# A change to a kernel

A Trainium2 kernel in raw Bass. Each change is traced through the code before it is run; then its result is given, and at the end why.

## The inputs

From the reference program:

~~~python
kernel_name = 'mk_flamingo_gated_d1_seqx_r4_b375f2'
~~~

The reference program's inputs, by name, type and shape:

~~~text
x: float32 [4, 512, 512]
ctx_1024: float32 [4, 512, 256]
g_xattn: float32 [1]
g_ffn: float32 [1]
L0_xattn_in_proj_w: float32 [512, 256]
L0_xattn_conv_w: float32 [512, 4]
L0_xattn_conv_b: float32 [512]
L0_xattn_x_proj_w: float32 [48, 512]
L0_xattn_dt_proj_w: float32 [512, 16]
L0_xattn_dt_proj_b: float32 [512]
L0_xattn_A_log: float32 [512, 16]
L0_xattn_D: float32 [512]
L0_ffn_W1: float32 [7, 512, 512]
L0_ffn_Wg: float32 [7, 512, 512]
L0_ffn_W2: float32 [7, 512, 512]
L0_ffn_Ws1: float32 [512, 512]
L0_ffn_Wsg: float32 [512, 512]
L0_ffn_Ws2: float32 [512, 512]
L0_ffn_gate_w: float32 [512, 7]
L0_ffn_gate_b: float32 [7]
L0_ffn_biases: float32 [7]
~~~

## The kernel

This version passes the check below. Parts that the changes do not touch are left out, as marked.

~~~python
from contextlib import ExitStack
import concourse.bass as bass
from concourse import mybir
F32 = mybir.dt.float32
F32R = mybir.dt.float32r
ALU = mybir.AluOpType
ACT = mybir.ActivationFunctionType
AX_X = mybir.AxisListType.X
P = 128
NAMES = ["x", "ctxT", "g_xattn", "g_ffn", "in_wT", "conv_w", "conv_b", "xproj_wT", "dt_wT", "dt_b", "A_log", "D",
         "W1", "Wg", "W2", "Ws1", "Wsg", "Ws2", "gate_w", "gate_b", "biases", "ident", "earlier"]
def gated_block(nc, t, out):
    NB, L, DI = t["x"].shape
    DM = t["ctxT"].shape[1]
    NE = t["W1"].shape[0]
    DS = t["A_log"].shape[1]
    DC = t["conv_w"].shape[1]
    DR = t["dt_wT"].shape[0]
    XP = DR + 2 * DS
    TOP_K = 3
    EPS = 1e-5
    T = DI // P
    KM = DM // P
    STEPS = NE + 1
# ... lines 25 to 28 left out
    split_dram = nc.dram_tensor("split_scratch", (STEPS, 3, P, T, 2 * DI), F32, kind="Internal").ap()
    with ExitStack() as ctx:
        def sb(name, shape, dt=F32):
            return ctx.enter_context(nc.sbuf_tensor(name, shape, dt))
        def sem(name):
            return ctx.enter_context(nc.semaphore(name))
        in_w = sb("in_w", [P, KM, DI])
        xproj_w = sb("xproj_w", [P, T, XP])
        dt_w = sb("dt_w", [DR, DI])
        conv_w = sb("conv_w", [P, T, DC])
# ... lines 39 to 49 stand in the diff
        gw_raw = sb("gw_raw", [P, T, NE])
        gw_hi = sb("gw_hi", [P, T, P], F32R)
# ... lines 52 to 54 left out
        ident = sb("ident", [P, P])
# ... lines 56 to 58 left out
        delta = sb("delta", [P, T, L])
        y_rows = sb("y_rows", [P, T, DI])
        z2 = sb("z2", [P, T, L])
        x1 = z2
        x_rows = delta
# ... lines 64 to 67 left out
        dA = [sb(f"dA{i}", [P, T, L]) for i in range(2)]
# ... lines 69 to 77 left out
        h_tmp = [sb(f"h_tmp{i}", [P, L]) for i in range(2)]
# ... lines 79 to 83 left out
        lmax = sb("lmax", [P, T])
        probs = sb("probs", [P, T, NE])
# ... lines 86 to 92 stand in the diff
        ps_h1 = [ctx.enter_context(nc.psum_tensor(f"ps_h1{i}", [P, L], F32)) for i in range(2)]
        ps_hg = ctx.enter_context(nc.psum_tensor("ps_hg", [P, L], F32))
        ps_y = [ctx.enter_context(nc.psum_tensor(f"ps_y{i}", [P, L], F32)) for i in range(3)]
        ps_mid = [ctx.enter_context(nc.psum_tensor(f"ps_mid{i}", [P, L], F32)) for i in range(2)] + [ps_y[2]]
        conv_ps = [ps_h1[0], ps_h1[1], ps_hg, ps_y[0]]
        first_y = conv_ps
# ... lines 99 to 101 left out
        setup_v = sem("setup_v")
        setup_a = sem("setup_a")
# ... lines 104 to 117 left out
        raw_ld1 = sem("raw_ld1")
        raw_ld2 = sem("raw_ld2")
# ... lines 120 to 126 stand in the diff
        ln_ready = sem("ln_ready")
        carry1 = sem("carry1")
# ... lines 129 to 131 left out
        du_ready = sem("du_ready")
        zstat = sem("zstat")
        zvar = sem("zvar")
# ... lines 135 to 141 stand in the diff
        scan_done = sem("scan_done")
        y_ready = sem("y_ready")
# ... lines 144 to 151 left out
        r_exp = sem("r_exp")
        coef_ready = sem("coef_ready")
# ... lines 154 to 160 stand in the diff
        y_done = sem("y_done")
        acc_done = sem("acc_done")
# ... lines 163 to 176 left out
        mid_read = [sem(f"mid_read{i}") for i in range(3)]
# ... lines 178 to 183 left out
        def some(count):
            return not (isinstance(count, int) and count <= 0)
# ... lines 186 to 193 left out
        def conv_in(m, et):
            return dA[0][:, et, :] if some(m) else conv_ps[et][:]
        def bcast(a, n):
            return a.rearrange("(a n) -> a n", a=1).broadcast_to([P, n])
        FRONT = ["xproj", "init0", "dt0", "init1", "dt1", "ccols", "dt2", "init2", "dt3", "init3", "z0", "z1", "z2", "z3"]
        FIRST_FRONT = ["xproj", "dt0", "dt1", "dt2", "dt3", "ccols", "z0", "z1", "z2", "z3"]
# ... lines 200 to 204 left out
        def mid(m, place):
            if not some(m):
                bank = FIRST_BANKS[place]
                return bank, FIRST_BANKS[:place].count(bank)
            return place % 2, 1 + place // 2 + MID_FIRST[place % 2] + MID_TURN // 2 * (m - 1)
        def taken(m, place):
            bank, before = mid(m, place)
            return mid_read[bank], before + 1
# ... lines 213 to 216 left out
        def front_place(m, name):
            return front_names(m).index(name)
# ... lines 219 to 223 left out
        def _(sp):
# ... lines 225 to 238 left out
            def load_xin(m):
                sp.wait_ge(scan_done, 2 * (DS * m - 1))
                sp.dma_start(dA[0][:], xin_dram[bass.ds(m, 1)].rearrange("a p t l -> p (a t) l")).then_inc(xin_ld, 16)
            def load_x(m):
                if some(m):
                    sp.wait_ge(scan_done, 2 * DS * m)
                sp.dma_start(dA[1][:], t["x"][bass.ds(m, 1)].rearrange("a (i p) d -> p (a i) d", p=P)).then_inc(xz_ld, 16)
# ... lines 246 to 248 left out
            def store_xd(m):
                sp.wait_ge(*taken(m, front_place(m, "xproj")))
# ... lines 251 to 282 left out
            def fetch_part(w, b, e, j):
# ... lines 284 to 290 left out
                sp.wait_ge(split_st[w][j], 16 * STEPS)
# ... lines 292 to 385 left out
            for i in range(T):
                sp.wait_ge(acc_done, T * (STEPS * NB - 1) + i + 1)
# ... lines 388 to 390 left out
        def _(pe):
# ... lines 392 to 417 left out
            def mid_free(bank, before):
                if some(before):
                    pe.wait_ge(mid_read[bank], before)
            def front(m, *names):
                for name in names:
                    bank, before = mid(m, front_place(m, name))
                    ps, kind, i = ps_mid[bank], name.rstrip("0123"), int(name[-1]) if name[-1] in "0123" else 0
                    mid_free(bank, before)
                    if kind == "xproj":
                        for et in range(T):
                            pe.wait_ge(u_ready, T * m + et + 1)
                            mm = pe.matmul(ps[0:XP, :], xproj_w[:, et, :], u[:, et, :], start=et == 0, stop=et == T - 1)
                    elif kind == "init":
                        for et in range(T):
                            mm = pe.matmul(ps[:, et * P:(et + 1) * P], u[:, et, i * P:(i + 1) * P], diag_D[:, et, :],
                                           start=True, stop=True)
                    elif kind == "dt":
                        pe.wait_ge(*taken(m, front_place(m, "xproj")))
                        mm = pe.matmul(ps[:], dt_w[:, i * P:(i + 1) * P], xdbl[0:DR, :], start=True, stop=True)
                    elif kind == "ccols":
                        pe.wait_ge(*taken(m, front_place(m, "xproj")))
                        for i in range(T):
                            mm = pe.matmul(ps[:, i * DS:(i + 1) * DS], xdbl[0:XP, i * P:(i + 1) * P],
                                           ident[0:XP, XP - DS:XP], start=True, stop=True)
                    else:
                        pe.wait_ge(zn_ready, T * (m + 1))
                        for et in range(T):
                            mm = pe.transpose(ps[:, et * P:(et + 1) * P], dA[1][:, et, i * P:(i + 1) * P], ident[:])
                    mm.then_inc(mid_done[bank], 1)
            def first_init(i):
                for et in range(T):
                    mm = pe.matmul(first_y[i][:, et * P:(et + 1) * P], u[:, et, i * P:(i + 1) * P], diag_D[:, et, :],
                                   start=et == 0, stop=False)
                mm.then_inc(init_done, 1)
            def first_add(n, i):
                pe.wait_ge(*taken(0, sum_place(0, n, i)))
                pe.matmul(first_y[i][:], ident[:], y_rows[:, i, :], start=False, stop=n == DS - 1).then_inc(first_sum, 1)
            def state_to_rows(m, n, i):
                bank, before = mid(m, sum_place(m, n, i))
                pe.wait_ge(scan_done, 2 * (DS * m + n + 1))
                mid_free(bank, before)
                for et in range(T):
                    mm = pe.transpose(ps_mid[bank][:, et * P:(et + 1) * P], st[n % 2][:, et, i * P:(i + 1) * P], ident[:])
                mm.then_inc(mid_done[bank], 1)
            def x2_to_columns(m):
                for i in range(T):
                    pe.wait_ge(x2_ready, T * m + i + 1)
                    if i < T // 2:
                        bank, before = mid(m, column_place(m, i))
                        ps, done = ps_mid[bank], mid_done[bank]
                        mid_free(bank, before)
# ... lines 469 to 475 stand in the diff
            def router_columns(b):
                bank, before = mid_router(b, 0)
                mid_free(bank, before)
                for k in range(T):
                    mm = three_passes(ps_mid[bank][:], [gw_hi[:, k, :], gw_lo[:, k, :]], [x_hi[:, k, :], x_lo[:, k, :]],
                                      ((0, 0), (0, 1), (1, 0)), k == 0, k == T - 1)
                mm.then_inc(mid_done[bank], 1)
            def router_rows(b):
                bank, before = mid_router(b, 1)
                pe.wait_ge(mid_read[0], mid_router(b, 0)[1] + 1)
                mid_free(bank, before)
                for i in range(T):
                    mm = pe.matmul(ps_mid[bank][:, i * 8:i * 8 + NE], logits_T[:, i * P:(i + 1) * P], ident[0:NE, 0:NE],
                                   start=True, stop=True)
                mm.then_inc(mid_done[bank], 1)
            def weights_ready(w, step, j):
                if isinstance(step, int) and step < STEPS:
# ... lines 493 to 495 left out
                else:
                    pe.wait_ge(split_ld[w][j], 16 * (step - STEPS + 1))
# ... lines 498 to 504 stand in the diff
                if j >= 1:
                    pe.wait_ge(h_made, T * step + j)
# ... lines 507 to 512 left out
            def down_high(step, tiles):
                for j in range(T):
                    pe.wait_ge(hh_ready, T * step + j + 1)
                    weights_ready(2, step, j)
                    for i in tiles:
                        three_passes(ps_y[i % 3][:], [h_hi[:, j, i * P:(i + 1) * P]], [half(2, j, 0), half(2, j, 1)],
                                     ((0, 0), (0, 1)), j == 0, False)
            def down_low(step, tiles):
                for i in tiles:
# ... lines 522 to 526 left out
            def step_(step, between=lambda g: None, before_down=None):
                for j in range(T):
                    up(step, j)
                    between(2 * j)
                    gate(step, j)
                    between(2 * j + 1)
                if some(step):
                    pe.wait_ge(acc_done, T * step)
                down_high(step, (0, 1))
                between(2 * T)
                down_low(step, (0, 1))
                between(2 * T + 1)
                down_high(step, (2,))
                down_low(step, (2,))
                between(2 * T + 2)
# ... lines 542 to 544 left out
                between(2 * T + 3)
            def shared_step(b, m=None):
                def between(g):
                    if g == 1:
                        router_columns(b)
                    if g == 3:
                        router_rows(b)
                    if m is not None:
                        front(m, *{5: ("xproj", "init0"), 6: ("dt0", "init1"), 7: ("dt1", "ccols"), 8: ("dt2", "init2"),
                                   9: ("dt3", "init3"), 10: ("z0", "z1")}.get(g, ()))
                pe.wait_ge(col_read, T // 2 * (b + 1))
                step_(STEPS * b, between)
            def state_sums(m, first):
                def between(g):
                    n = first + g // T
                    if 0 <= n < DS:
                        state_to_rows(m, n, g % T)
                    if first == DS - 1 and g == 2 * T + 2:
                        x2_to_columns(m)
                return between
            def batch(b, m):
                shared_step(b, m)
                step_(STEPS * b + 1, lambda g: front(m, *{4: ("z2",), 5: ("z3",)}.get(g, ())))
                for e in range(2, NE):
                    step_(STEPS * b + e, state_sums(m, 3 * (e - 2)))
                step_(STEPS * b + NE, state_sums(m, DS - 1))
            pe.wait_ge(setup_v, 1)
            keep_warm(WARM_START, ps_h1[0])
            pe.wait_ge(in_w_ld, 16)
            pe.wait_ge(ctx_ld, 16)
            for et in range(T):
                in_proj(0, et)
# ... lines 577 to 583 stand in the diff
            for i in range(T):
                first_init(i)
# ... lines 586 to 588 left out
            front(0, "z1", "z2", "z3")
            for et in range(AHEAD):
                in_proj(2, et)
            for n in range(DS):
# ... lines 593 to 603 left out
                first_add(n, 0)
                state_to_rows(0, n, 3)
# ... lines 606 to 612 stand in the diff
            with pe.Fori(1, NB - 1) as b:
                batch(b, b + 1)
            shared_step(NB - 1)
            with pe.Fori(1, STEPS) as e:
                step_(STEPS * (NB - 1) + e)
        @block.scalar
        def _(act):
            first = [
                (conv_w[:], t["conv_w"].rearrange("(t p) c -> p t c", p=P)),
                (conv_b[:], t["conv_b"]),
            ]
# ... lines 624 to 630 stand in the diff
            def front_conv(m, tiles=range(T)):
                if some(m):
                    act.wait_ge(bmul_done, 2 * DS * m)
                if some(m):
                    act.wait_ge(xin_ld, 16 * m)
                for et in tiles:
                    if not some(m):
# ... lines 638 to 659 stand in the diff
                bank, before = mid(m, front_place(m, f"init{i}"))
                act.wait_ge(mid_done[bank], before + 1)
                act.activation(y_rows[:, i, :], ps_mid[bank][:], ACT.Copy).then_inc(mid_read[bank], 1)
            def front_xd(m):
                bank, before = mid(m, front_place(m, "xproj"))
                act.wait_ge(mid_done[bank], before + 1)
                if some(m):
                    act.wait_ge(xd_st, 16 * m)
                act.activation(xdbl[:], ps_mid[bank][0:XP, :], ACT.Copy).then_inc(mid_read[bank], 1)
            def front_ccols(m):
                bank, before = mid(m, front_place(m, "ccols"))
                act.wait_ge(mid_done[bank], before + 1)
                ps = ps_mid[bank][:, 0:T * DS].rearrange("p (t n) -> p t n", t=T)
                act.activation(c_cols[:], ps, ACT.Copy).then_inc(mid_read[bank], 1)
            def front_dt(m, et):
                if et == 0:
                    act.wait_ge(u_ready, T * (m + 1))
                bank, before = mid(m, front_place(m, f"dt{et}"))
                act.wait_ge(mid_done[bank], before + 1)
                act.activation(dA[0][:, et, :], ps_mid[bank][:], ACT.Abs, bias=dt_b[:, et:et + 1]).then_inc(dt_read, 1)
                act.activation(delta[:, et, :], ps_mid[bank][:], ACT.Relu, bias=dt_b[:, et:et + 1]).then_inc(mid_read[bank], 1)
                act.wait_ge(dt_read, T * m + et + 1)
                act.activation(dA[0][:, et, :], dA[0][:, et, :], ACT.Exp, scale=-1.0).then_inc(e_ready, 1)
            def front_ln(m, tiles):
                if 0 in tiles:
                    if some(m):
                        act.wait_ge(xh_ready, T * m)
                for et in tiles:
                    act.wait_ge(e_ready, T * m + et + 1)
                    act.activation(st[0][:, et, :], dA[0][:, et, :], ACT.Ln, bias=ones[:, 0:1]).then_inc(ln_ready, 1)
            def decay(m, n, et):
# ... lines 691 to 693 left out
                if et % 2 == 0 and some(DS * m + n - 1):
                    act.wait_ge(scan_done, 2 * (DS * m + n - 2) + et // 2 + 1)
                act.activation(dA[odd][:, et, 1:L], delta[:, et, 1:L], ACT.Exp,
                               scale=neg_A[:, et, n:n + 1]).then_inc(da_ready, 1)
            def decays(m, first, last):
                for q in range(first, last):
                    if q < T * DS:
                        decay(m, q // T, q % T)
            def first_scale(n, i):
                bank, before = mid(0, sum_place(0, n, i))
# ... lines 704 to 706 left out
                act.activation(y_rows[:, i, :], ps_mid[bank][:], ACT.Copy, scale=c_cols[:, i, n:n + 1]).then_inc(mid_read[bank], 1)
            def stage(m, et):
                bank, q = stage_bank(m, et)[0], T * (m - 1) + et
                if q >= 2:
                    act.wait_ge(xin_st[et % 2], 16 * (q // 2))
                act.wait_ge(inproj_done, T * m + et + 1)
                act.activation(staged[et % 2], bank[:], ACT.Copy).then_inc(in_staged, 1)
                act.wait_ge(in_staged, q + 1)
                act.dma_start(xin_dram[m][:, et, :], staged[et % 2]).then_inc(xin_st[et % 2], 16)
            def x_high(m):
                for i in range(T):
                    if i < T // 2:
                        bank, before = mid(m, column_place(m, i))
                        act.wait_ge(mid_done[bank], before + 1)
                        ps = ps_mid[bank]
                    else:
                        act.wait_ge(col_done, T // 2 * m + i - T // 2 + 1)
                        ps = ps_h1[i % 2]
                    ps = ps[:].rearrange("p (k l) -> p k l", k=T)
                    act.activation(x_hi[:, :, i * P:(i + 1) * P], ps, ACT.Copy).then_inc(xh_ready, 1)
            def router_exp(b):
                act.wait_ge(r_sub, b + 1)
                act.activation(probs[:], logits[:], ACT.Exp).then_inc(r_exp, 1)
            def router_columns(b):
# ... lines 731 to 733 left out
                act.activation(logits_T[:], ps_mid[bank][0:NE, :], ACT.Copy).then_inc(mid_read[bank], 1)
            def router_rows(b):
                bank, before = mid_router(b, 1)
                act.wait_ge(mid_done[bank], before + 1)
                if some(b):
                    act.wait_ge(r_exp, b)
                ps = ps_mid[bank][:, 0:8 * T].rearrange("p (i e) -> p i e", e=8)[:, :, 0:NE]
                act.activation(logits[:], ps, ACT.Copy).then_inc(mid_read[bank], 1)
            def split_hi(step, w, name, j):
                act.wait_ge(raw_ld[w], 16 * (step + 1))
                if some(step):
                    act.wait_ge(split_st[w][j], 16 * step)
                sel = (slice(None), slice(None), slice(j * P, (j + 1) * P)) if w < 2 else (slice(None), j)
                act.activation(half(w, j, 0), w_raw[w][sel], ACT.Copy).then_inc(name, 1)
            def up(step, between=None, split=True, after=None):
                for j in range(T):
# ... lines 750 to 756 stand in the diff
                        between(j)
                    act.wait_ge(h_made, T * step + j + 1)
                    act.activation(h_hi[:, j, :], h_tmp[j % 2][:], ACT.Copy).then_inc(hh_ready, 1)
                    if split:
                        split_hi(step + 1, 1, wgh, j)
                    if after:
                        after(j)
            def split_down(step, tiles=range(T)):
                for j in tiles:
# ... lines 766 to 769 left out
            def first_round(step):
                return isinstance(step, int) and step < STEPS
            def shared_step(b, m=None):
                def between(j):
# ... lines 774 to 787 stand in the diff
                    if j == 2:
                        front_xd(m)
                        front_init(m, 0)
                    if j == 3:
                        front_dt(m, 1)
                        front_ccols(m)
                        for et in range(2, T):
# ... lines 795 to 819 stand in the diff
                    x_high(0)
                    front_conv(m)
                shared_step(b, m)
# ... lines 823 to 856 stand in the diff
                front_dt(0, et)
            front_ccols(0)
# ... lines 859 to 867 stand in the diff
            for n in range(DS):
                decays(0, T * (n + 2), T * (n + 2) + 2)
                for i in range(T):
                    first_scale(n, i)
                decays(0, T * (n + 2) + 2, T * (n + 3))
# ... lines 873 to 875 left out
                if n % 2 and q < 2 * T:
                    stage(2 + q // T, q % T)
            for b in range(NB - 1):
                batch(b, b + 1)
# ... lines 880 to 885 stand in the diff
        def _(dve):
            def front_conv(m, taps):
                for k in taps:
                    back_ = DC - 1 - k
                    for et in range(T):
# ... lines 891 to 894 left out
                        dve.scalar_tensor_tensor(out=u[:, et, back_:L], in0=conv_in(m, et)[:, 0:L - back_],
                                                 scalar=conv_w[:, et, k:k + 1], in1=u[:, et, back_:L],
                                                 op0=ALU.mult, op1=ALU.add).then_inc(conv_done, 1)
            def first_conv(et):
                for k in range(DC - 1):
# ... lines 900 to 902 left out
                    else:
                        dve.wait_ge(conv_done, (DC - 1) * et + k)
# ... lines 905 to 924 stand in the diff
                for i in range(T):
                    last = dve.bn_aggr(mv[:, i, :], bn[:, i, :])
                last.then_inc(mv_done, 1)
                dve.wait_ge(mv_done, 2 * m + (1 if stat_done is zstat else 2))
                dve.tensor_scalar(var_eps[:], mv[:, :, 1], EPS, None, ALU.add).then_inc(var_done, 1)
            def front_z_stats(m, tiles):
                dve.wait_ge(xz_ld, 16 * (m + 1))
                for i in tiles:
                    dve.bn_stats(bn[:, i, :], dA[1][:, i, :]).then_inc(zstat, 1)
            def front_zn(m):
                dve.wait_ge(zrstd, m + 1)
# ... lines 936 to 950 stand in the diff
            def front_carry(m, tiles):
                for et in tiles:
                    dve.wait_ge(e_ready, T * m + et + 1)
                    dve.tensor_scalar(st[1][:, et, :], dA[0][:, et, :], 1.0, None, ALU.add).then_inc(carry1, 1)
                for et in tiles:
                    dve.wait_ge(carry1, T * m + et + 1)
                    dve.scalar_tensor_tensor(out=st[1][:, et, :], in0=st[1][:, et, :], scalar=-1.0, in1=dA[0][:, et, :],
                                             op0=ALU.add, op1=ALU.subtract).then_inc(carry2, 1)
                for et in tiles:
                    dve.wait_ge(carry2, T * m + et + 1)
                    dve.wait_ge(*taken(m, front_place(m, f"dt{et}")))
                    dve.tensor_tensor(delta[:, et, :], delta[:, et, :], st[1][:, et, :], ALU.subtract).then_inc(carry3, 1)
            def front_delta(m):
                for et in range(T):
                    dve.wait_ge(ln_ready, T * m + et + 1)
                    dve.wait_ge(carry3, T * m + et + 1)
                    dve.tensor_tensor(delta[:, et, :], delta[:, et, :], st[0][:, et, :], ALU.add).then_inc(delta_ready, 1)
                front_zero(m, 0)
            def front_du(m):
                dve.wait_ge(delta_ready, T * (m + 1))
                if some(m):
                    dve.wait_ge(*taken(m, front_place(m, "init3")))
# ... lines 973 to 980 stand in the diff
                if h == 0:
                    dve.wait_ge(bc_ld[odd], 16 * (DS // RING * m + n // RING + 1))
                    dve.wait_ge(du_ready, m + 1)
                dve.tensor_tensor(st[odd][:, two], u[:, two],
                                  b_all[odd][:].rearrange("p (a l) -> p a l", a=1).broadcast_to([P, 2, L]),
                                  ALU.mult).then_inc(bmul_done, 1)
            def scan(m, n, h):
# ... lines 988 to 990 left out
                flat = [v[odd][:, 2 * h:2 * h + 2].rearrange("p t l -> p (t l)") for v in (dA, st)]
                dve.tensor_tensor_scan(flat[1], flat[0], flat[1], 0.0, ALU.mult, ALU.add).then_inc(scan_done, 1)
            def sum_rows(m, n, i):
                bank, before = mid(m, sum_place(m, n, i))
                dve.wait_ge(mid_done[bank], before + 1)
                dve.scalar_tensor_tensor(out=y_rows[:, i, :], in0=ps_mid[bank][:], scalar=c_cols[:, i, n:n + 1],
                                         in1=y_rows[:, i, :], op0=ALU.mult, op1=ALU.add).then_inc(mid_read[bank], 1)
            def slot(m, n, r):
# ... lines 999 to 1003 left out
                if n < DS:
# ... lines 1005 to 1018 stand in the diff
                for i in tiles:
                    dve.wait_ge(y_ready, T * m + i + 1)
                    dve.tensor_tensor(x1[:, i, :], y_rows[:, i, :], x_rows[:, i, :], ALU.add).then_inc(x1_ready, 1)
                for i in tiles:
                    dve.wait_ge(x1_ready, T * m + i + 1)
                    dve.bn_stats(bn[:, i, :], x1[:, i, :]).then_inc(x2stat, 1)
            def make_x2(m):
                dve.wait_ge(x2rstd, m + 1)
                for i in range(T):
                    dve.tensor_scalar(st[0][:, i, :], x1[:, i, :], mv[:, i, 0:1], rstd[:, i:i + 1],
                                      ALU.subtract, ALU.mult).then_inc(x2_ready, 1)
            def x_low(m):
                for i in range(T):
                    if i < T // 2:
                        bank, before = mid(m, column_place(m, i))
                        ps, read = ps_mid[bank], mid_read[bank]
                    else:
                        ps, read = ps_h1[i % 2], col_read
# ... lines 1037 to 1040 left out
            def router(m, part):
                links = 12
                first = 6
                done = [first if part else 0]
                def link(ins):
                    done[0] += 1
                    ins.then_inc(r_chain, 1)
                    dve.wait_ge(r_chain, links * m + done[0])
                def over(v):
                    return v.rearrange("p (t a) -> p t a", a=1).broadcast_to([P, T, NE])
                gb = gate_b[:].rearrange("p (a e) -> p a e", a=1).broadcast_to([P, T, NE])
                bb = biases[:].rearrange("p (a e) -> p a e", a=1).broadcast_to([P, T, NE])
                if part == 0:
                    dve.wait_ge(mid_read[1], mid_router(m, 1)[1] + 1)
                    link(dve.tensor_tensor(logits[:], logits[:], gb, ALU.add))
                    link(dve.tensor_reduce(lmax[:], logits[:], AX_X, ALU.max))
                    dve.tensor_tensor(logits[:], logits[:], over(lmax[:]), ALU.subtract).then_inc(r_sub, 1)
                    dve.wait_ge(r_exp, m + 1)
                    link(dve.tensor_reduce(psum_[:], probs[:], AX_X, ALU.add))
                    link(dve.reciprocal(psum_[:], psum_[:]))
                    link(dve.tensor_tensor(probs[:], probs[:], over(psum_[:]), ALU.mult))
                    link(dve.tensor_tensor(biased[:], probs[:], bb, ALU.add))
                    assert done[0] == first
                    return
                mine = biased[:].rearrange("p t (e a) -> p t e a", a=1).broadcast_to([P, T, NE, NE])
                other = biased[:].rearrange("p t (a e) -> p t a e", a=1).broadcast_to([P, T, NE, NE])
                tie = earlier[:].rearrange("p (a e) f -> p a e f", a=1).broadcast_to([P, T, NE, NE])
                for i in range(T):
                    dve.tensor_tensor(eq[:, i], other[:, i], mine[:, i], ALU.is_equal)
                    last = dve.tensor_tensor(gt[:, i], other[:, i], mine[:, i], ALU.is_gt)
                link(last)
                for i in range(T):
                    last = dve.tensor_tensor(eq[:, i], eq[:, i], tie[:, i], ALU.mult)
                link(last)
                link(dve.tensor_tensor(gt, gt, eq, ALU.add))
                link(dve.tensor_reduce(rank[:], gt, AX_X, ALU.add))
                link(dve.scalar_tensor_tensor(out=coef[:], in0=rank[:], scalar=float(TOP_K), in1=probs[:],
                                              op0=ALU.is_lt, op1=ALU.mult))
# ... lines 1079 to 1085 stand in the diff
            def step_(step, e, between=lambda p: None):
# ... lines 1087 to 1104 stand in the diff
                between(2 * T)
                add_out(0)
                between(2 * T + 1)
                add_out(1)
                between(2 * T + 2)
                add_out(2)
                between(2 * T + 3)
                add_out(3)
            dve.memset(ones[:], 1.0)
            dve.memset(gw_hi[:].bitcast(F32), 0.0)
            dve.memset(gw_lo[:].bitcast(F32), 0.0)
            dve.memset(minus_half[:], -0.5).then_inc(setup_v, 1)
# ... lines 1117 to 1142 stand in the diff
            front_delta(0)
# ... lines 1144 to 1152 stand in the diff
                if n >= 2:
                    bank, before = mid(0, sum_place(0, n - 2, T - 1))
# ... lines 1155 to 1165 left out
            def batch(b, m):
                if b == 0:
                    x_low(0)
                def shared(p):
                    late = 2 if b == 0 else 0
                    if late and p < late:
# ... lines 1172 to 1185 stand in the diff
                        front_carry(m, (2, 3))
                    if p == 11:
# ... lines 1188 to 1201 stand in the diff
                def last(p):
                    slot(m, DS + p // T, p % T) if p <= T else None
# ... lines 1204 to 1217 left out
                step_(STEPS * b, None, shared)
                step_(STEPS * b + 1, 0, first_routed)
                for e in range(2, NE):
                    step_(STEPS * b + e, e - 1, lambda p: slot(m, 3 * (e - 2) + 1 + p // T, p % T))
                step_(STEPS * b + NE, NE - 1, last)
# ... lines 1223 to 1226 left out
            step_(STEPS * (NB - 1), None)
            router(NB - 1, 0)
            router(NB - 1, 1)
            with dve.Fori(0, NE) as e:
                step_(STEPS * (NB - 1) + e + 1, e)
        @block.gpsimd
        def _(pool):
# ... lines 1234 to 1241 left out
            def h_low(step, j):
                pool.wait_ge(hh_ready, T * step + j + 1)
                pool.tensor_tensor(h_lo[:, j, :], h_tmp[j % 2][:], h_hi[:, j, :].bitcast(F32),
# ... lines 1245 to 1277 left out
            pool.wait_ge(setup_v, 1)
# ... lines 1279 to 1310 left out
~~~

## The check

Each version is built for the chip and then run in the instruction-level simulator with its race detector on. The run must end, and the outputs must be finite and agree with the reference within bounds. A version can fail by a data race, a semaphore race, a deadlock, NaN or inf, wrong values, a read of memory that it has not written, or a refusal by the build. The simulator fills memory that was never written with NaN and refuses most reads of bytes that still belong to an earlier tile.

## Change 1, to the kernel above

~~~diff
--- before.py
+++ after.py
@@ -39,11 +39,10 @@
         conv_b = sb("conv_b", [P, T])
         dt_b = sb("dt_b", [P, T])
         neg_A = sb("neg_A", [P, T, DS])
-        half_D = sb("half_D", [P, T])
+        D_col = sb("D_col", [P, T])
         gates = sb("gates", [P, 2])
         gate_tanh = sb("gate_tanh", [P, 2])
-        half_tgf = sb("half_tgf", [P, 1])
-        half_tgx = sb("half_tgx", [P, 1])
+        tgx, tgf = gate_tanh[:, 0:1], gate_tanh[:, 1:2]
         diag_D = sb("diag_D", [P, T, P])
         ones = sb("ones", [P, 1])
         minus_half = sb("minus_half", [P, T])
@@ -86,7 +85,7 @@
         psum_ = sb("psum_", [P, T])
         biased = sb("biased", [P, T, NE])
         pause = sb("pause", [P, 1])
-        first_act = sb("first_act", [P, 1])
+        table_out = sb("table_out", [P, 1])
         rank = sb("rank", [P, T, NE])
         coef = sb("coef", [P, T, NE])
         next_ctxT = acc[:, 0:KM]
@@ -120,7 +119,7 @@
         inproj_done = sem("inproj_done")
         tap0_done = sem("tap0_done")
         conv_done = sem("conv_done")
-        ut_done = sem("ut_done")
+        table_in = sem("table_in")
         u_ready = sem("u_ready")
         dt_read = sem("dt_read")
         e_ready = sem("e_ready")
@@ -135,7 +134,6 @@
         mv_done = sem("mv_done")
         zrstd = sem("zrstd")
         zn_ready = sem("zn_ready")
-        zt_ready = sem("zt_ready")
         zero_done = sem("zero_done")
         da_ready = sem("da_ready")
         bmul_done = sem("bmul_done")
@@ -154,7 +152,6 @@
         h1_done = sem("h1_done")
         hg_done = sem("hg_done")
         t_done = sem("t_done")
-        m_done = sem("m_done")
         h_made = sem("h_made")
         hh_ready = sem("hh_ready")
         hl_ready = sem("hl_ready")
@@ -469,7 +466,7 @@
                     else:
                         ps, done = ps_h1[i % 2], col_done
                         if some(m):
-                            pe.wait_ge(m_done, T * STEPS * m)
+                            pe.wait_ge(t_done, T * STEPS * m)
                     for k in range(T):
                         mm = pe.transpose(ps[:, k * P:(k + 1) * P], st[0][:, i, k * P:(k + 1) * P], ident[:])
                     mm.then_inc(done, 1)
@@ -498,7 +495,7 @@
             def up(step, j):
                 weights_ready(0, step, j)
                 if j >= 2:
-                    pe.wait_ge(m_done, T * step + j - 1)
+                    pe.wait_ge(t_done, T * step + j - 1)
                 product(ps_h1[j % 2], 0, j).then_inc(h1_done, 1)
             def gate(step, j):
                 weights_ready(1, step, j)
@@ -577,7 +574,6 @@
             for et in range(2):
                 in_proj(1, et)
             pe.wait_ge(const_ld, 16 * NCONST)
-            pe.wait_ge(setup_v, 2)
             keep_warm(WARM_CONV, ps_mid[0])
             front(0, "xproj", "dt0", "dt1", "dt2", "dt3", "ccols")
             pe.wait_ge(setup_a, 2 + T)
@@ -606,7 +602,7 @@
                 for i in range(1, T):
                     first_add(n, i)
             pe.wait_ge(in_staged, T * (NB - 1))
-            pe.wait_ge(setup_v, 8)
+            pe.wait_ge(setup_v, 4)
             keep_warm(WARM_NORM, ps_y[1])
             x2_to_columns(0)
             batch(0, 1)
@@ -624,7 +620,7 @@
             small = [
                 (xproj_w[:], t["xproj_wT"].rearrange("(t p) c -> p t c", p=P)),
                 (dt_w[:], t["dt_wT"]),
-                (half_D[:], t["D"]),
+                (D_col[:], t["D"]),
                 (gates[:, 0:1], bcast(t["g_xattn"], 1)),
                 (gates[:, 1:2], bcast(t["g_ffn"], 1)),
             ]
@@ -638,22 +634,25 @@
                         act.wait_ge(inproj_done, et + 1)
                     act.activation(u[:, et, :], conv_in(m, et), ACT.Identity, bias=conv_b[:, et:et + 1],
                                    scale=conv_w[:, et, DC - 1:DC]).then_inc(tap0_done, 1)
-            def front_tanh(m, tiles=range(T)):
-                if some(m):
-                    act.wait_ge(scan_done, 2 * DS * m)
+            def table(func):
+                if loads:
+                    act.wait_ge(table_in, len(loads))
+                loads.append(func)
+                act.activation(table_out[:], ones[:], func).then_inc(table_in, 1)
+            def front_silu(m, tiles=range(T)):
                 for et in tiles:
                     if some(m):
                         act.wait_ge(conv_done, T * (DC - 1) * m + T * (DC - 2) + et + 1)
                     else:
                         act.wait_ge(conv_done, (DC - 1) * (et + 1))
-                    act.activation(dA[0][:, et, :], u[:, et, :], ACT.Tanh, scale=0.5).then_inc(ut_done, 1)
+                    act.activation(u[:, et, :], u[:, et, :], ACT.Silu).then_inc(u_ready, 1)
             def front_z(m, tiles):
                 if some(m):
                     act.wait_ge(acc_done, T * (STEPS * (m - 1) + 1))
                 for i in tiles:
                     bank, before = mid(m, front_place(m, f"z{i}"))
                     act.wait_ge(mid_done[bank], before + 1)
-                    act.activation(z2[:, i, :], ps_mid[bank][:], ACT.Tanh, scale=0.5).then_inc(zt_ready, 1)
+                    act.activation(z2[:, i, :], ps_mid[bank][:], ACT.Silu).then_inc(mid_read[bank], 1)
             def front_init(m, i):
                 if i == 0 and some(m):
                     act.wait_ge(x1_ready, T * m)
@@ -750,7 +749,7 @@
                     act.wait_ge(h1_done, T * step + j + 1)
                     if j >= 2:
                         act.wait_ge(hl_ready, T * step + j - 1)
-                    act.activation(h_tmp[j % 2][:], ps_h1[j % 2][:], ACT.Tanh, scale=0.5).then_inc(t_done, 1)
+                    act.activation(h_tmp[j % 2][:], ps_h1[j % 2][:], ACT.Silu).then_inc(t_done, 1)
                     if split:
                         split_hi(step + 1, 0, w1h, j)
                     if between:
@@ -774,14 +773,15 @@
                     if j == 3 and m is not None:
                         front_dt(m, 0)
                         front_init(m, 1)
+                        router_exp(b)
                 def after(j):
                     if j == 0:
                         if some(b) and m is not None:
-                            front_tanh(m)
+                            front_silu(m)
                         router_columns(b)
                     if j == 1:
                         if b == 0:
-                            front_tanh(m)
+                            front_silu(m)
                         router_rows(b)
                     if m is None:
                         return
@@ -795,25 +795,34 @@
                             front_dt(m, et)
                             front_init(m, et)
                         front_ln(m, range(T))
+                        table(ACT.Silu)
                 up(STEPS * b, between, first_round(STEPS * b), after)
                 if first_round(STEPS * b):
                     down(STEPS * b)
-            def routed_step(step, after=None):
-                up(step, None, first_round(step + 1), after)
+            def routed_step(step, after=None, between=None):
+                up(step, between, first_round(step + 1), after)
                 if first_round(step + 1):
                     down(step)
             def batch(b, m):
                 def first_routed(j):
                     if j == 0:
-                        router_exp(b)
                         front_z(m, (0, 1))
-                    if j == 1:
-                        decays(m, 0, 2)
                     if j == 2:
                         front_z(m, (2, 3))
-                        decays(m, 2, T)
                     if j == 3:
-                        decays(m, T, 2 * T)
+                        table(ACT.Exp)
+                        decays(m, 0, 2 * T)
+                        table(ACT.Silu)
+                def second(j):
+                    if j == 0:
+                        table(ACT.Exp)
+                        decays(m, ahead, ahead + T)
+                        table(ACT.Silu)
+                def third(j):
+                    if j == T - 1 and ahead + T < T * DS:
+                        table(ACT.Exp)
+                        decays(m, ahead + T, ahead + 3 * T)
+                        table(ACT.Silu)
                 if some(b):
                     store_out(b - 1)
                 else:
@@ -823,34 +832,34 @@
                 routed_step(STEPS * b + 1, first_routed)
                 for e in range(2, NE):
                     ahead = T * (3 * (e - 2) + 2)
-                    routed_step(STEPS * b + e, lambda j: decays(m, ahead + 3 * j, ahead + 3 * (j + 1)))
+                    routed_step(STEPS * b + e, third, second)
                 routed_step(STEPS * b + NE, lambda j: front_conv(m + 1) if j == T - 1 and m + 1 < NB else None)
                 x_high(m)
             def store_out(b):
                 act.wait_ge(acc_done, T * STEPS * (b + 1))
                 act.dma_start(out[bass.ds(b, 1)].rearrange("a (i p) d -> p (a i) d", p=P), acc[:]).then_inc(out_st, 16)
+            loads = []
             act.dma_start(in_w[:], t["in_wT"].rearrange("(k p) e -> p k e", p=P)).then_inc(in_w_ld, 16)
             for dst, src in first:
                 act.dma_start(dst, src).then_inc(conv_ld, 16)
             for dst, src in small:
                 act.dma_start(dst, src).then_inc(const_ld, 16)
             act.wait_ge(setup_v, 1)
-            act.activation(first_act[:], ones[:], ACT.Tanh)
+            table(ACT.Silu)
             act.wait_ge(conv_ld, 16 * NCONV)
             front_conv(0, (0, 1))
-            front_tanh(0, (0,))
+            front_silu(0, (0,))
             front_conv(0, (2,))
-            front_tanh(0, (1,))
+            front_silu(0, (1,))
             front_conv(0, (3,))
             act.wait_ge(const_ld, 16 * NCONST)
             act.activation(gate_tanh[:], gates[:], ACT.Tanh).then_inc(setup_a, 1)
+            front_silu(0, (2,))
+            stage(1, 0)
+            front_silu(0, (3,))
             act.activation(neg_A[:], neg_A[:], ACT.Exp).then_inc(setup_a, 1)
-            front_tanh(0, (2,))
-            stage(1, 0)
-            front_tanh(0, (3,))
-            act.wait_ge(setup_v, 3)
             for et in range(T):
-                act.activation(diag_D[:, et, :], ident[:], ACT.Copy, scale=half_D[:, et:et + 1]).then_inc(setup_a, 1)
+                act.activation(diag_D[:, et, :], ident[:], ACT.Copy, scale=D_col[:, et:et + 1]).then_inc(setup_a, 1)
             front_xd(0)
             stage(1, 1)
             for et in range(T):
@@ -859,9 +868,10 @@
             front_ln(0, range(T))
             decays(0, 0, T)
             stage(1, 2)
-            front_z(0, (0, 1))
+            table(ACT.Silu)
+            front_z(0, range(T))
             stage(1, 3)
-            front_z(0, (2, 3))
+            table(ACT.Exp)
             decays(0, T, 2 * T)
             for et in range(AHEAD):
                 stage(2, et)
@@ -880,6 +890,7 @@
             store_out(NB - 2)
             shared_step(NB - 1)
             router_exp(NB - 1)
+            table(ACT.Silu)
             with act.Fori(1, STEPS) as e:
                 up(STEPS * (NB - 1) + e, split=False)
         @block.vector
@@ -905,20 +916,11 @@
                     dve.scalar_tensor_tensor(out=u[:, et, back_:L], in0=conv_in(0, et)[:, 0:L - back_],
                                              scalar=conv_w[:, et, k:k + 1], in1=u[:, et, back_:L],
                                              op0=ALU.mult, op1=ALU.add).then_inc(conv_done, 1)
-            def first_silu(et):
-                dve.wait_ge(ut_done, et + 1)
-                dve.scalar_tensor_tensor(out=u[:, et, :], in0=dA[0][:, et, :], scalar=1.0, in1=u[:, et, :],
-                                         op0=ALU.add, op1=ALU.mult).then_inc(u_ready, 1)
             def first_low(w, j):
                 hi, lo = ((w1h, w1l), (wgh, wgl), (w2h, w2l))[w]
                 raw = w_raw[w][:, :, j * P:(j + 1) * P] if w < 2 else w_raw[w][:, j]
                 dve.wait_ge(hi, j + 1)
                 dve.tensor_tensor(half(w, j, 1), raw, half(w, j, 0).bitcast(F32), ALU.subtract).then_inc(lo, 1)
-            def front_silu(m):
-                for et in range(T):
-                    dve.wait_ge(ut_done, T * m + et + 1)
-                    dve.scalar_tensor_tensor(out=u[:, et, :], in0=dA[0][:, et, :], scalar=1.0, in1=u[:, et, :],
-                                             op0=ALU.add, op1=ALU.mult).then_inc(u_ready, 1)
             def mean_and_var(m, stat_done, var_done):
                 dve.wait_ge(stat_done, T * (m + 1))
                 dve.memset(pause[:], 0.0)
@@ -936,15 +938,10 @@
                 for i in range(T):
                     dve.tensor_scalar(dA[1][:, i, :], dA[1][:, i, :], mv[:, i, 0:1], rstd[:, i:i + 1],
                                       ALU.subtract, ALU.mult).then_inc(zn_ready, 1)
-            def front_z2(m, tiles):
-                for i in tiles:
-                    bank, before = mid(m, front_place(m, f"z{i}"))
-                    dve.wait_ge(zt_ready, T * m + i + 1)
-                    dve.scalar_tensor_tensor(out=z2[:, i, :], in0=z2[:, i, :], scalar=1.0, in1=ps_mid[bank][:],
-                                             op0=ALU.add, op1=ALU.mult).then_inc(mid_read[bank], 1)
             def front_zero(m, odd):
                 if odd:
                     dve.wait_ge(zero_done, 2 * m + 1)
+                    dve.wait_ge(*taken(m, front_place(m, f"z{T - 1}")))
                 else:
                     dve.wait_ge(delta_ready, T * (m + 1))
                 dve.memset(dA[odd][:, :, 0:1], 0.0).then_inc(zero_done, 1)
@@ -973,8 +970,7 @@
                 else:
                     dve.wait_ge(init_done, T)
                 dve.wait_ge(*taken(m, front_place(m, "xproj")))
-                dve.scalar_tensor_tensor(out=u[:], in0=delta[:], scalar=0.5, in1=u[:],
-                                         op0=ALU.mult, op1=ALU.mult).then_inc(du_ready, 1)
+                dve.tensor_tensor(u[:], delta[:], u[:], ALU.mult).then_inc(du_ready, 1)
             def bmul(m, n, h):
                 N, odd = DS * m + n, n % 2
                 two = slice(2 * h, 2 * h + 2)
@@ -1005,14 +1001,16 @@
                     (bmul if r % 2 == 0 else scan)(m, n, r // 2)
             def first_make_y():
                 for i in range(T):
+                    dve.wait_ge(*taken(0, front_place(0, f"z{i}")))
                     dve.wait_ge(first_sum, T * (DS - 1) + i + 1)
-                    dve.scalar_tensor_tensor(out=y_rows[:, i, :], in0=first_y[i][:], scalar=half_tgx[:, 0:1],
+                    dve.scalar_tensor_tensor(out=y_rows[:, i, :], in0=first_y[i][:], scalar=tgx,
                                              in1=z2[:, i, :], op0=ALU.mult, op1=ALU.mult).then_inc(y_ready, 1)
             def make_y(m, tiles):
                 for i in tiles:
                     bank, before = mid(m, sum_place(m, DS - 1, i))
                     dve.wait_ge(mid_read[bank], before + 1)
-                    dve.scalar_tensor_tensor(out=y_rows[:, i, :], in0=y_rows[:, i, :], scalar=half_tgx[:, 0:1],
+                    dve.wait_ge(*taken(m, front_place(m, f"z{i}")))
+                    dve.scalar_tensor_tensor(out=y_rows[:, i, :], in0=y_rows[:, i, :], scalar=tgx,
                                              in1=z2[:, i, :], op0=ALU.mult, op1=ALU.mult).then_inc(y_ready, 1)
             def residual(m, tiles):
                 dve.wait_ge(xres_ld, 16 * (m + 1))
@@ -1079,7 +1077,7 @@
                 link(dve.tensor_reduce(psum_[:], coef[:], AX_X, ALU.add))
                 dve.reciprocal(psum_[:], psum_[:]).then_inc(coef_ready, 1)
                 dve.wait_ge(coef_ready, 2 * m + 1)
-                dve.scalar_tensor_tensor(out=coef[:], in0=coef[:], scalar=half_tgf[:, 0:1], in1=over(psum_[:]),
+                dve.scalar_tensor_tensor(out=coef[:], in0=coef[:], scalar=tgf, in1=over(psum_[:]),
                                          op0=ALU.mult, op1=ALU.mult).then_inc(coef_ready, 1)
                 dve.wait_ge(coef_ready, 2 * m + 2)
                 assert done[0] == links
@@ -1087,18 +1085,15 @@
                 def add_out(i):
                     dve.wait_ge(y_done, T * step + i + 1)
                     if e is None:
-                        scale, before = half_tgf[:, 0:1], x1
+                        scale, before = tgf, x1
                     else:
                         dve.wait_ge(acc_done, T * step + i)
                         scale, before = coef[:, i, bass.ds(e, 1)], acc
                     dve.scalar_tensor_tensor(out=acc[:, i, :], in0=ps_y[i % 3][:], scalar=scale, in1=before[:, i, :],
                                              op0=ALU.mult, op1=ALU.add).then_inc(acc_done, 1)
                 for j in range(T):
+                    between(2 * j)
                     dve.wait_ge(t_done, T * step + j + 1)
-                    dve.scalar_tensor_tensor(out=h_tmp[j % 2][:], in0=h_tmp[j % 2][:], scalar=1.0, in1=ps_h1[j % 2][:],
-                                             op0=ALU.add, op1=ALU.mult).then_inc(m_done, 1)
-                    between(2 * j)
-                    dve.wait_ge(m_done, T * step + j + 1)
                     dve.wait_ge(hg_done, T * step + j + 1)
                     dve.tensor_tensor(h_tmp[j % 2][:], h_tmp[j % 2][:], ps_hg[:], ALU.mult).then_inc(h_made, 1)
                     between(2 * j + 1)
@@ -1117,26 +1112,17 @@
             first_conv(0)
             first_conv(1)
             dve.wait_ge(const_ld, 16 * NCONST)
-            dve.wait_ge(setup_v, 1)
-            dve.tensor_scalar(xproj_w[:], xproj_w[:], 0.5, None, ALU.mult).then_inc(setup_v, 1)
-            dve.tensor_scalar(half_D[:], half_D[:], 0.5, None, ALU.mult).then_inc(setup_v, 1)
-            first_silu(0)
             first_conv(2)
-            first_silu(1)
             first_conv(3)
-            first_silu(2)
-            first_silu(3)
             front_z_stats(0, range(T))
             mean_and_var(0, zstat, zvar)
             dve.wait_ge(warm, WARM_START + WARM_CONV)
             dve.tensor_copy(gw_hi[:, :, 0:NE], gw_raw[:]).then_inc(setup_v, 1)
-            dve.wait_ge(setup_v, 4)
+            dve.wait_ge(setup_v, 2)
             dve.tensor_tensor(gw_lo[:, :, 0:NE], gw_raw[:], gw_hi[:, :, 0:NE].bitcast(F32), ALU.subtract).then_inc(setup_v, 1)
             dve.wait_ge(setup_a, 2)
-            dve.tensor_scalar(half_tgf[:], gate_tanh[:, 1:2], 0.5, None, ALU.mult).then_inc(setup_v, 1)
             dve.tensor_scalar(neg_A[:], neg_A[:], -1.0, None, ALU.mult).then_inc(setup_v, 1)
-            dve.tensor_scalar(half_tgx[:], gate_tanh[:, 0:1], 0.5, None, ALU.mult).then_inc(setup_v, 1)
-            dve.wait_ge(setup_v, 8)
+            dve.wait_ge(setup_v, 4)
             front_zn(0)
             front_carry(0, (0, 1))
             front_carry(0, (2, 3))
@@ -1144,9 +1130,7 @@
             front_du(0)
             bmul(0, 0, 0)
             bmul(0, 0, 1)
-            front_z2(0, (0, 1))
             scan(0, 0, 0)
-            front_z2(0, (2, 3))
             front_zero(0, 1)
             scan(0, 0, 1)
             for n in range(1, DS):
@@ -1172,14 +1156,14 @@
                         front_conv(m, (p,))
                     if p == late:
                         front_conv(m, (DC - 2,))
-                    if p == late + 1:
-                        front_silu(m)
                     if p == late + 2:
                         front_z_stats(m, range(T))
                     if p == late + 3:
                         mean_and_var(m, zstat, zvar)
                     if p == late + 5:
                         front_zn(m)
+                    if p == 7:
+                        router(b, 0)
                     if p == 8:
                         front_carry(m, (0, 1))
                     if p == 10:
@@ -1188,14 +1172,9 @@
                         front_delta(m)
                         front_du(m)
                 def first_routed(p):
-                    if p == 1:
-                        router(b, 0)
                     if p == 3:
-                        front_z2(m, (0, 1))
+                        router(b, 1)
                     if p == 5:
-                        router(b, 1)
-                    if p == 7:
-                        front_z2(m, (2, 3))
                         front_zero(m, 1)
                     if p >= 2 * T:
                         slot(m, 0, p % T)
~~~

### Trace

**Step 1, the hunks.**
- SBUF: `half_D` becomes `D_col`. `half_tgf` and `half_tgx` give way to views `tgx`, `tgf` of `gate_tanh`. `first_act` becomes `table_out`.
- Semaphores: `table_in` is new; `ut_done`, `zt_ready`, `m_done` go.
- PE: `ps_h1` reuse waits on `t_done`; the `setup_v` 2 wait goes; 8 becomes 4.
- ACT: Silu for u, z and h; `table()`; decays regrouped; `router_exp` moved into the shared step; `neg_A` Exp moved later; the `setup_v` 3 wait goes.
- DVE: both u silus, `front_z2`, the h multiply-add and five scalings go. `front_zero`, `make_y` and `first_make_y` gain waits. `between(2*j)` stands before the `t_done` wait. Router parts move to shared p=7 and routed p=3.

**Step 2, arithmetic.** The old u was u(1+tanh(u/2)) = 2·silu(u), cancelled by 0.5 in `xproj_w`, `half_D` and du. All three halves are gone, and u is silu(u). The old z2 and h were doubled as well, paired with `half_tgx` and `half_tgf`; these are now `tgx` and `tgf`. `coef` uses `tgf`, and so does the shared scale. No factor is left over.

**Step 3, startup counts.** `setup_v`: memsets 1, `gw_hi` 2, `gw_lo` 3, `neg_A` 4. The waits are 1, 2, 4 and PE's 4, all reachable. `tgx` and `tgf` are written by ACT before `setup_a` 1; DVE waits `setup_a` 2 before either use. `D_col` is loaded on `const_ld`, and ACT waits `const_ld` before `diag_D`. The unscaled `xproj_w` needs only PE's `const_ld` wait. DVE no longer writes either buffer.

**Step 4, does the startup order lock?** ACT does silu(0) at `conv_done` 3, tap 2, silu(1) at 6, tap 3, then silu(2) at 9 and silu(3) at 12. DVE runs `first_conv` 0, 1, 2, 3, needing only taps and loads. DVE's later `setup_a` 2 comes after its four convolutions, so ACT's moved `neg_A` Exp is reachable. `stage(1, 0)` needs PE's in_proj(1,0), which comes before PE's wait on xproj. No cycle appears.

**Step 5, u.** For m≥1 silu et waits `conv_done` T(DC-1)m+T(DC-2)+et+1, the last tap of that tile, then increments `u_ready`. The lost `scan_done` wait guarded a write to `dA[0]` that no longer exists. `front_dt` overwrites `dA[0]` after `u_ready` T(m+1), which follows all taps that read it. DVE's du write waits for `init_done` or `init3`, and for xproj, so PE's reads are finished. Closed.

**Step 6, h and `ps_h1`.** DVE no longer reads `ps_h1`. PE up(j) for j=2 waits `t_done` T·step+1, ACT's read of j=0; j=3 waits +2. For j=0 of the next step, `down_high` has waited on all four `hh_ready`, each behind its own Silu. `x2_to_columns` waits `t_done` T·STEPS·m, every use so far. DVE's multiply waits on both `t_done` and `hg_done`. Sound.

**Step 7, z.** ACT now reads each z bank once and increments `mid_read` itself, one increment per place as before; PE's `mid_free` keeps different increments in series. z2 aliases x1: ACT waits `acc_done` T(STEPS(m-1)+1), the end of the shared step that reads x1. DVE's reads gain `taken(m, ... z{i})`. Could `front_zero(m, 1)` hit `dA[1]` before PE's transposes end? It waits for z3's `mid_read`; matmuls complete in program order per the Trainium skill's TensorE page, so z0 to z2 are finished too.

**Step 8, first routed step.** ACT reads z0, z1 after j=0, z2, z3 after j=2, and runs decays 0 to 2T after j=3. PE's z2 at g=4 needs z0 read, already possible. DVE p=5 waits for z3, which PE issues at g=5 after gate(2), needing `h_made` of j=1 only. ACT's after(2) needs `h_made` j=2, issued before p=5. DVE first needs a decay in p=8 to 11, after `h_made` j=3 has released ACT. This closes.

**Step 9, later decays.** For e=2, `ahead`=2T: `second` makes n=2 at j=0, waiting for scan n=0 from the previous step. DVE scans n=1 at p=1 and 3 and n=2 at p=5 and 7. `third` makes n=3, 4 after j=3, waiting for scans 1 and 2, the last at p=7, right after `h_made` j=3. DVE's scan 3 at p=9 then proceeds. A middle e shifts all by 3; at the tail `q < T * DS` stops the extra indices. The total per step is still 3T. The start of `decay` is left out; its printed `scan_done` wait covers reuse of `dA`.

**Step 10, `between(2*j)` before `t_done`.** Can a row sum block PE? DVE p=0 needs at most PE's g=11 of the previous step, which needs nothing from DVE's current multiply. p=4 needs g=3, after gate(1), which needs `h_made` j=0, already issued. p=6 needs g=5, after up(2) and gate(2), which need ACT's j=0 Silu and `h_made` j=1, also before. The head of `slot` is left out.

**Step 11, router.** ACT in between(3) waits `r_sub` b+1, before its own `h_made` j=3 wait. DVE reaches p=7 after multiplying j=3: the Silu of j=3 precedes between(3), and gate(3) needs `h_made` 3 plus dt0 and init1, whose banks ACT freed in after(2). DVE then waits `r_exp`, which ACT can give. For b=0, `front_zn` also stands at p=7, ahead of `router(b, 0)`, and waits `zrstd`. If its producer sat behind `h_low(0, 3)`, a cycle would close through `hh_ready`. The producer is in lines left out; nothing printed puts it there. `mean_and_var` at p=5 lets it run before `hh_ready` of j=3.
`r_chain` keeps 6 and 12. `probs` and `biased` are untouched until p=3 of the routed step; `coef` is rewritten by DVE after its own older reads, before add_out of e=0. Storage of `eq` and `gt` is left out. The last batch skips the in-step exp (`m is not None`) and calls `router_exp(NB - 1)` afterwards, once.

**Step 12, `table`.** `loads` is a Python list, and all calls are outside `act.Fori`. Call k waits `table_in` k, raised by the previous write of `table_out`, so the rewrites are ordered. `ones` is covered by `setup_v` 1. Silu is a listed function, and ACT may read PSUM and write SBUF. Views as [P,1] scalars are legal.

**Step 13, weighing.** No printed line yields a fault. The riskiest changed access is ACT's write of z2, closed by `act.wait_ge(acc_done, ...)` and DVE's `taken` waits. The riskiest new wait is `router_exp` in between(3), closed by DVE reaching p=7 without ACT's later work, save for the unseen `zrstd` producer. The forecast is a pass, with a hang as the main alternative.

Verdict before the run: it passes the check (chance of passing: 77 in 100).

### Result

The version passed the check. It also gave the right result on a Trainium2 chip.

## Why change 1 passed

A near version failed with a data race:

~~~text
RaceCondition: Single-core race (core 0)
WRITE(dA1) without proper synchronization with prior op READ(dA1) which is PE instruction #55, but this WRITE is only synchronized with PE instructions through #54.
Prior Instruction I-1329 :  PE Matmult wait:S[zn_ready]>=4 out=[dt.float32@ps_mid0_set:[[512, 128], [1, 128]]] in=[dt.float32@ident_set:[[128, 128], [1, 128]], dt.float32@dA1_set:[[2048, 128], [1, 128]]] start_tensor_calc=True stop_tensor_calc=True is_transpose=True tile_size=(128, 128) tile_position=(0, 0) 
Current Instruction I-9086 : DVE Memset wait:S[zero_done]>=1 out=[dt.float32@dA1_set:[[2048, 128], [512, 4]]] mode=Const constant=0  update:S[zero_done]++1
~~~

From that version to this one:

~~~diff
--- before.py
+++ after.py
@@ -869,7 +869,9 @@
             decays(0, 0, T)
             stage(1, 2)
+            table(ACT.Silu)
+            front_z(0, range(T))
+            stage(1, 3)
+            table(ACT.Exp)
             decays(0, T, 2 * T)
-            stage(1, 3)
-            front_z(0, range(T))
             for et in range(AHEAD):
                 stage(2, et)
@@ -940,4 +942,5 @@
                 if odd:
                     dve.wait_ge(zero_done, 2 * m + 1)
+                    dve.wait_ge(*taken(m, front_place(m, f"z{T - 1}")))
                 else:
                     dve.wait_ge(delta_ready, T * (m + 1))
~~~

The weakest place is the startup call `front_zero(0, 1)`: DVE's memset of `dA[1][:, :, 0:1]` while PE's z transposes read `dA[1]`. In the kernel before the change, `front_z2(0, (2, 3))` stood just ahead of it and waited `zt_ready`, which ACT raised only after z3's `mid_done`. The change removes `front_z2`, so that order had to be restored.

The line that restores it is `dve.wait_ge(*taken(m, front_place(m, f"z{T - 1}")))`. ACT raises that `mid_read` after z3's `mid_done`. MATMULs complete in program order, per the Trainium skill's TensorE page, so the earlier z transposes are finished too.

The near version lacked the wait. Its message names a DVE Memset with `wait:S[zero_done]>=1`, which is `2 * m + 1` at m=0, against a PE transpose reading `dA1` under `zn_ready>=4`. DVE was ordered with PE only through #54, not #55.

The startup order on ACT matters as well. `front_z(0, range(T))` precedes `decays(0, T, 2 * T)`, as the z reads did before the change but not in the near version, so ACT writes `dA[1]` after the transposes. Adding the wait with the near version's order would likely hang if `decay` waits on `zero_done`; those lines are left out and this is not run. The rule, that a write must be ordered after another engine's reads, comes from the message.

The trace in hindsight. The forecast was right. Step 7 decided it: it named the `front_zero(m, 1)` memset of `dA[1]` against PE's transposes and closed it with z3's `mid_read`. It did not trace the startup call where the near version failed, nor did step 4 cover ACT's `front_z` before `decays`.

One sentence of step 6 is false as written: "DVE no longer reads `ps_h1`". DVE no longer reads it for h, but `x_low` still reads `ps_h1[i % 2]`, and `first_make_y` reads `first_y`, whose first two banks are `ps_h1`. PE's wait on `col_read` in `shared_step` covers the `x_low` reads, so the step's conclusion stands. Step 4's counts 3, 6, 9 and 12 assume DC is 4. Step 1's "five scalings" holds only with the 0.5 in `front_du` counted beside four removed `tensor_scalar` instructions.

Steps 9, 10 and 11 rested on left-out lines: the start of `decay`, the head of `slot`, the producer of `zrstd` and the storage of `eq` and `gt`. The pass settles these doubts for the simulated run, and the chip's result was right too.

To carry over. When a change removes an instruction on one engine, list the waits it carried and check each later write on that engine, startup included, against the reads those waits covered. Where a new wait replaces them, check that the engine which meets it reaches that point first.
